# Software-pipelined macaron block (FFN, RoPE attention, FFN) over 16 batches with hand-written semaphores

A Trainium2 kernel in raw Bass, reviewed for correctness before it was run.

## The reference

~~~python
import numpy as np
import jax
import jax.numpy as jnp
def _softmax(x, axis=-1):
    return jax.nn.softmax(x, axis=axis)
def _gelu(x):
    return jax.nn.gelu(x, approximate=True)
def _silu(x):
    return jax.nn.silu(x)
def _sigmoid(x):
    return jax.nn.sigmoid(x)
def _layernorm(x, axis=-1, eps=1e-05):
    m = jnp.mean(x, axis=axis, keepdims=True)
    v = jnp.var(x, axis=axis, keepdims=True)
    return (x - m) / jnp.sqrt(v + eps)
def _scatter_add(tgt, idx, src, axis=0):
    return tgt.at[idx].add(src)
def _segment_sum(src, seg, n):
    return jax.ops.segment_sum(src, seg, n)
kernel_name = 'mk_macaron_d1_jaxref_r4_c60d41'
def setup_inputs(seed: int=0):
    np.random.seed(seed)
    _w = jnp.asarray
    def _L0_attn_setup():
        import jax, jax.numpy as jnp
        import numpy as np
        B, S, D, H = (4, 512, 256, 16)
        HD = D // H
        def rope(x):
            d = x.shape[-1]
            inv_freq = 1.0 / 10000.0 ** (jnp.arange(0, d, 2, dtype=jnp.float32) / d)
            pos = jnp.arange(x.shape[1], dtype=jnp.float32)
            ang = pos[:, None] * inv_freq[None, :]
            cos, sin = (jnp.cos(ang), jnp.sin(ang))
            x1, x2 = (x[..., 0::2], x[..., 1::2])
            r1 = x1 * cos - x2 * sin
            r2 = x1 * sin + x2 * cos
            return jnp.stack([r1, r2], axis=-1).reshape(x.shape)
        key = jax.random.key(seed)
        ks = jax.random.split(key, 9)
        s = 1.0 / np.sqrt(D)
        def lin(k):
            kw, kb = jax.random.split(k)
            W = jax.random.uniform(kw, (D, D), jnp.float32, -s, s)
            b = jax.random.uniform(kb, (D,), jnp.float32, -s, s)
            return (W, b)
        Wq, bq = lin(ks[0])
        Wk, bk = lin(ks[1])
        Wv, bv = lin(ks[2])
        W0, b0 = lin(ks[3])
        x = jax.random.normal(ks[4], (B, S, D), jnp.float32)
        return {'x': x, 'Wq': Wq, 'bq': bq, 'Wk': Wk, 'bk': bk, 'Wv': Wv, 'bv': bv, 'W0': W0, 'b0': b0}
    _L0_attn_in = _L0_attn_setup()
    def _L0_ffn_setup():
        import jax, jax.numpy as jnp
        import numpy as np
        B, T, D, H, R, N = (16, 256, 256, 64, 64, 8)
        key = jax.random.key(seed)
        ks = jax.random.split(key, 8)
        s = lambda k, shape, fan: jax.random.normal(k, shape, jnp.float32) / np.sqrt(fan)
        return {'x': jax.random.normal(ks[0], (B, T, D), jnp.float32), 'W_base': s(ks[1], (D, D), D), 'b_base': jnp.zeros((D,), jnp.float32), 'W_enc': s(ks[2], (N, D, H), D), 'b_enc': jnp.zeros((N, H), jnp.float32), 'W_dec': s(ks[3], (N, H, D), H), 'b_dec': jnp.zeros((N, D), jnp.float32), 'W_down': s(ks[4], (N, D, R), D), 'b_down': jnp.zeros((N, R), jnp.float32), 'W_up': s(ks[5], (N, R, D), R), 'b_up': jnp.zeros((N, D), jnp.float32), 'connected_idx': jnp.arange(N, dtype=jnp.int32)}
    _L0_ffn_in = _L0_ffn_setup()
    _d = {'L0_attn_x': _L0_attn_in['x'], 'L0_attn_Wq': _L0_attn_in['Wq'], 'L0_attn_bq': _L0_attn_in['bq'], 'L0_attn_Wk': _L0_attn_in['Wk'], 'L0_attn_bk': _L0_attn_in['bk'], 'L0_attn_Wv': _L0_attn_in['Wv'], 'L0_attn_bv': _L0_attn_in['bv'], 'L0_attn_W0': _L0_attn_in['W0'], 'L0_attn_b0': _L0_attn_in['b0'], 'L0_ffn_W_base': _L0_ffn_in['W_base'], 'L0_ffn_b_base': _L0_ffn_in['b_base'], 'L0_ffn_W_enc': _L0_ffn_in['W_enc'], 'L0_ffn_b_enc': _L0_ffn_in['b_enc'], 'L0_ffn_W_dec': _L0_ffn_in['W_dec'], 'L0_ffn_b_dec': _L0_ffn_in['b_dec'], 'L0_ffn_W_down': _L0_ffn_in['W_down'], 'L0_ffn_b_down': _L0_ffn_in['b_down'], 'L0_ffn_W_up': _L0_ffn_in['W_up'], 'L0_ffn_b_up': _L0_ffn_in['b_up'], 'L0_ffn_connected_idx': _L0_ffn_in['connected_idx']}
    _x0 = _d['L0_attn_x']
    _d['L0_attn_x'] = jax.random.normal(jax.random.fold_in(jax.random.key(seed), 1), (16, 512, 256), dtype=_x0.dtype)
    del _x0
    return _d
def reference(L0_attn_x, L0_attn_Wq, L0_attn_bq, L0_attn_Wk, L0_attn_bk, L0_attn_Wv, L0_attn_bv, L0_attn_W0, L0_attn_b0, L0_ffn_W_base, L0_ffn_b_base, L0_ffn_W_enc, L0_ffn_b_enc, L0_ffn_W_dec, L0_ffn_b_dec, L0_ffn_W_down, L0_ffn_b_down, L0_ffn_W_up, L0_ffn_b_up, L0_ffn_connected_idx):
    def _L0_attn_ref(x, Wq, bq, Wk, bk, Wv, bv, W0, b0):
        import jax, jax.numpy as jnp
        import numpy as np
        B, S, D, H = (4, 512, 256, 16)
        HD = D // H
        def rope(x):
            d = x.shape[-1]
            inv_freq = 1.0 / 10000.0 ** (jnp.arange(0, d, 2, dtype=jnp.float32) / d)
            pos = jnp.arange(x.shape[1], dtype=jnp.float32)
            ang = pos[:, None] * inv_freq[None, :]
            cos, sin = (jnp.cos(ang), jnp.sin(ang))
            x1, x2 = (x[..., 0::2], x[..., 1::2])
            r1 = x1 * cos - x2 * sin
            r2 = x1 * sin + x2 * cos
            return jnp.stack([r1, r2], axis=-1).reshape(x.shape)
        q = x @ Wq + bq
        k = x @ Wk + bk
        v = x @ Wv + bv
        q = rope(q)
        k = rope(k)
        b, s, _ = x.shape
        qh = q.reshape(b, s, H, HD).transpose(0, 2, 1, 3)
        kh = k.reshape(b, s, H, HD).transpose(0, 2, 1, 3)
        vh = v.reshape(b, s, H, HD).transpose(0, 2, 1, 3)
        scores = jnp.einsum('bhqd,bhkd->bhqk', qh, kh) / jnp.sqrt(jnp.float32(HD))
        attn = jax.nn.softmax(scores, axis=-1)
        out = jnp.einsum('bhqk,bhkd->bhqd', attn, vh)
        out = out.transpose(0, 2, 1, 3).reshape(b, s, D)
        return out @ W0 + b0
    def _L0_ffn_ref(x, W_base, b_base, W_enc, b_enc, W_dec, b_dec, W_down, b_down, W_up, b_up, connected_idx):
        import jax, jax.numpy as jnp
        import numpy as np
        B, T, D, H, R, N = (16, 256, 256, 64, 64, 8)
        base = jnp.einsum('btd,de->bte', x, W_base) + b_base
        h = jax.nn.relu(jnp.einsum('btd,ndh->nbth', x, W_enc) + b_enc[:, None, None, :])
        recon = jnp.einsum('nbth,nhd->nbtd', h, W_dec) + b_dec[:, None, None, :]
        losses = jnp.mean((recon - x[None]) ** 2, axis=(2, 3))
        top1 = jnp.argmin(losses, axis=0)
        adp = connected_idx[top1]
        Wd, bd = (W_down[adp], b_down[adp])
        Wu, bu = (W_up[adp], b_up[adp])
        mid = jax.nn.relu(jnp.einsum('btd,bdr->btr', x, Wd) + bd[:, None, :])
        adapter_out = jnp.einsum('btr,brd->btd', mid, Wu) + bu[:, None, :]
        return base + adapter_out
    x = L0_attn_x
    x = x + 0.5 * _L0_ffn_ref(_layernorm(x, axis=-1), L0_ffn_W_base, L0_ffn_b_base, L0_ffn_W_enc, L0_ffn_b_enc, L0_ffn_W_dec, L0_ffn_b_dec, L0_ffn_W_down, L0_ffn_b_down, L0_ffn_W_up, L0_ffn_b_up, L0_ffn_connected_idx)
    x = x + _L0_attn_ref(_layernorm(x, axis=-1), L0_attn_Wq, L0_attn_bq, L0_attn_Wk, L0_attn_bk, L0_attn_Wv, L0_attn_bv, L0_attn_W0, L0_attn_b0)
    x = x + 0.5 * _L0_ffn_ref(_layernorm(x, axis=-1), L0_ffn_W_base, L0_ffn_b_base, L0_ffn_W_enc, L0_ffn_b_enc, L0_ffn_W_dec, L0_ffn_b_dec, L0_ffn_W_down, L0_ffn_b_down, L0_ffn_W_up, L0_ffn_b_up, L0_ffn_connected_idx)
    return x
_drawn_inputs = setup_inputs
def setup_inputs(seed=0):
    import zlib
    import numpy as np
    out = dict(_drawn_inputs(seed))
    spreads = {'L0_ffn_b_base': (0.0, 0.1),
     'L0_ffn_b_enc': (0.0, 0.1),
     'L0_ffn_b_dec': (0.0, 0.1),
     'L0_ffn_b_down': (0.0, 0.1),
     'L0_ffn_b_up': (0.0, 0.1)}
    factors = {'L0_attn_Wq': 8.0,
     'L0_attn_bq': 8.0,
     'L0_attn_Wk': 8.0,
     'L0_attn_bk': 8.0,
     'L0_attn_bv': 3.463}
    for name, (base, spread) in spreads.items():
        noise = np.random.default_rng([zlib.crc32(name.encode()), seed]).standard_normal(out[name].shape)
        drawn = base * np.exp(spread * noise) if base else spread * noise
        out[name] = jnp.asarray(drawn.astype(out[name].dtype))
    for name, factor in factors.items():
        out[name] = (out[name] * factor).astype(out[name].dtype)
    return out
~~~

## The kernel

A first version; none has passed the check yet.

The kernel runs both adapter-selecting FFNs and the 16-head attention for 16 batches. It overlaps the attention of batch i with the first FFN and the projections of batch i+1 and with the second FFN of batch i-1. Every engine walks one shared `schedule`, and three PSUM banks rotate through `Turns`, so bank numbers and semaphore counts agree on all engines. Expert losses come from Gram matrices instead of explicit reconstructions, and attention scores use queries and keys split into three bf16 parts. The row maximum is subtracted inside the second score matmul by two extra contraction rows.

~~~python
from contextlib import ExitStack
import numpy as np
import concourse.bass as bass
from concourse import mybir
F32 = mybir.dt.float32
BF16 = mybir.dt.bfloat16
I32 = mybir.dt.int32
ALU = mybir.AluOpType
ACT = mybir.ActivationFunctionType
AX = mybir.AxisListType
B, S, D = 16, 512, 256
H, HD = 16, 16
N, R = 8, 64
T = S // 128
C = D // 128
G = H // 4
NP = N // 2
EPS = 1e-5
SCALE = 1.0 / 4.0
BLOCKS = 6
KB = BLOCKS * HD
Q_PARTS = (0, 0, 1, 0, 2, 1)
K_PARTS = (0, 1, 0, 2, 0, 1)
GT = D + 1 + R
CONST = dict(ident=128, cos=C * S, sin=C * S, half=N, less=N)
def constants():
    inv = (np.float32(1.0) / np.float32(10000.0) ** (np.arange(0, D, 2, dtype=np.float32) / np.float32(D)))
    ang = np.arange(S, dtype=np.float32)[:, None] * inv.astype(np.float32)[None, :]
    d = np.arange(D)
    cos = np.cos(ang)[:, d // 2].T.reshape(C, 128, S)
    sin = (np.sin(ang)[:, d // 2].T * np.where(d % 2, 1.0, -1.0)[:, None]).reshape(C, 128, S)
    n = np.arange(N)
    half = (np.arange(128)[:, None] // R == n[None, :] % 2)
    rows = [np.eye(128), *cos, *sin, half, np.tile(n - N, (128, 1))]
    return np.concatenate([r.astype(np.float32) for r in rows], axis=1)
class Batch:
    def __init__(self, number, odd, ahead=0):
        self.number, self.odd, self.ahead = number, odd % 2, ahead
    def __add__(self, d):
        return Batch(self.number + d, self.odd + d, self.ahead + d)
    def __sub__(self, d):
        return self + (-d)
class Signal:
    def __init__(self, sem, per, unit=1):
        self.sem, self.per, self.unit = sem, per, unit
    def at(self, b, event):
        value = (b.number * self.per + event + 1) * self.unit
        return self.sem, max(value, 0) if isinstance(value, int) else value
class Turns:
    def __init__(self, reads=None):
        self.taken, self.next, self.reads = [0, 0, 0], 0, reads
        self.last, self.iteration = [None, None, None], 0
    def take(self, i, reader):
        bank = self.next
        self.next = (bank + 1) % 3
        self.taken[bank] = self.taken[bank] + 1
        wait = None
        if reader:
            if self.last[bank]:
                signal, ahead, event, iteration = self.last[bank]
                wait = signal.at(i + (ahead + iteration - self.iteration), event)
            signal, batch, event = reader
            self.last[bank] = (signal, batch.ahead, event, self.iteration)
        return bank, self.taken[bank], wait
TAKES = dict(op=1, tr=C, en=1, gr=1, cost=1, dn=1, up=1, va=1, qk=1, mt=1, nt=1, ot=C)
def schedule(do, turns, i, now, old, new, load):
    turns.next = 0
    turns.iteration += 1
    p, n = i - 1, i + 1
    def step(name, *args):
        readers = turns.reads[name](*args) if turns.reads and name in TAKES else [None] * TAKES.get(name, 0)
        banks = [turns.take(i, reader) for reader in readers]
        if name in do:
            do[name](*args, *([banks] if banks else []))
    def dense(s, half):
        at = (s, half)
        if old:
            if at == (0, 0): step("op", p, 0)
            if at == (0, 1): step("op", p, 1)
            if at == (1, 0): step("ln", p, 1)
            if at == (3, 1): step("tr", p, 1)
            if at == (8, 1): step("en", p, 1, 0)
            if at == (9, 1): step("en", p, 1, 1)
            if at == (10, 1): step("en", p, 1, 2)
            if at == (11, 0): step("en", p, 1, 3)
            if at == (14, 1): step("gr", p, 1, 0)
            if at == (15, 1): step("gr", p, 1, 1)
            if at == (17, 0): step("gr", p, 1, 2)
            if at == (18, 0): step("gr", p, 1, 3)
            if at == (19, 0): step("cost", p, 1)
            if at == (19, 1): step("pick", p, 1)
            if at == (22, 0): step("dn", p, 1)
        if new:
            if at == (0, 0): step("ln", n, 0)
            if at == (1, 0): step("tr", n, 0)
            if at == (1, 1): step("en", n, 0, 0)
            if at == (2, 0): step("en", n, 0, 1)
            if at == (2, 1): step("en", n, 0, 2)
            if at == (3, 0): step("en", n, 0, 3)
            if at == (4, 0): step("gr", n, 0, 0)
            if at == (5, 0): step("gr", n, 0, 1)
            if at == (6, 0): step("gr", n, 0, 2)
            if at == (7, 0): step("gr", n, 0, 3)
            if at == (8, 0): step("cost", n, 0)
            if at == (8, 1): step("pick", n, 0)
            if at == (11, 1): step("dn", n, 0)
            if at == (12, 0): step("up", n, 0, 0)
            if at == (13, 0): step("up", n, 0, 1)
            if at == (13, 1): step("ln", n, 2)
            if at == (16, 0):
                step("tr", n, 2)
                step("qk", n, 0)
            if at == (16, 1): step("ro1", n, 0)
            if at == (17, 0): step("ro2", n, 0)
            if at == (17, 1): step("ro3", n, 0)
            for k, slot in ((1, 19), (2, 20), (3, 21)):
                if at == (slot, 0): step("qk", n, k)
                if at == (slot, 1): step("ro1", n, k)
                if at == (slot + 1, 0): step("ro2", n, k)
                if at == (slot + 1, 1): step("ro3", n, k)
        if load and at == (13, 1):
            step("load", i + 2)
        if now:
            if half == 1 and s in (4, 8, 12, 16): step("mt", i, s // 4 - 1)
            if at == (22, 0):
                for t in range(T):
                    step("nt", i, t)
        if at == (23, 0):
            if old: step("up", p, 1, 0)
            if new:
                step("va", n, 0)
                step("va", n, 1)
            if now: step("ot", i)
            if old: step("up", p, 1, 1)
            if old: step("store", p)
    for s in range(24):
        for half in (0, 1):
            if now:
                if 5 <= s < 21: step("s2", i, s - 5, half)
                if s < 16: step("s1", i, s, half)
                if half == 0 and 6 <= s < 22: step("pv", i, s - 6)
            dense(s, half)
def walk(engine, do, reads=None):
    turns = Turns(reads)
    def one(i, number, odd):
        schedule(do, turns, Batch(number, odd), now=0 <= i < B, old=1 <= i <= B, new=i + 1 < B, load=i + 2 < B)
    def known(i):
        one(i, i, i)
    if "load" in do:
        do["load"](Batch(0, 0))
    for i in (-1, 0, 1):
        known(i)
    per = Turns()
    for _ in range(2):
        schedule({}, per, Batch(2, 0), True, True, True, True)
    start, trips = list(turns.taken), (B - 4) // 2
    with engine.Fori(0, trips) as k:
        turns.taken = [start[x] + k * per.taken[x] for x in range(3)]
        one(2, k * 2 + 2, 0)
        one(3, k * 2 + 3, 1)
    turns.taken = [start[x] + trips * per.taken[x] for x in range(3)]
    for i in range(2 + 2 * trips, B + 1):
        known(i)
def macaron(nc, x_in, Wq, bq, Wk, bk, Wv, bv, W0, b0, W_base, b_base, W_enc, b_enc, W_dec, b_dec, W_down, b_down,
            W_up, b_up, connected_idx, const, out):
    with ExitStack() as ctx:
        def sb(name, shape, dt=F32):
            return ctx.enter_context(nc.sbuf_tensor(name, shape, dt))
        def sem(name):
            return ctx.enter_context(nc.semaphore(name))
        def sig(name, per, unit=1):
            return Signal(sem(name), per, unit)
        w_q, w_k, w_v, w_0, w_b = (sb(n, [128, C, D]) for n in ("w_q", "w_k", "w_v", "w_0", "w_b"))
        w_e = sb("w_e", [128, C, N, R])
        wd_all = sb("wd_all", [128, C, N, R])
        wu_all = sb("wu_all", [R + 1, N, D])
        gram_w = sb("gram_w", [128, NP, GT])
        bqk = sb("bqk", [128, 2, C])
        bd_t = sb("bd_t", [R, N])
        bd_sum = sb("bd_sum", [128, N])
        bdec = sb("bdec", [128, C, N])
        bv_bc, b0_bc = sb("bv_bc", [128, D]), sb("b0_bc", [128, D])
        be3 = sb("be3", [3, N * R], BF16)
        ones3 = sb("ones3", [3, 128], BF16)
        ones = sb("ones", [128, 128])
        cst = sb("cst", [128, sum(CONST.values())])
        ident_b = sb("ident_b", [128, 128], BF16)
        cidx = sb("cidx", [128, N])
        power = sb("power", [128, T, 1])
        ofs, v = 0, {}
        for name, width in CONST.items():
            v[name] = cst[:, ofs:ofs + width]
            ofs += width
        ident = v["ident"]
        xin = sb("xin", [128, T, D])
        x1 = [sb(f"x1_{o}", [128, T, D]) for o in range(2)]
        x2 = sb("x2", [128, T, D])
        xn = [sb(f"xn{s}", [128, T, D + 1 if s < 2 else D]) for s in range(2)]
        xn.append(sb("xn2", [128, T, D]))
        xT = [sb(f"xT{s}", [128, C, S]) for s in range(3)]
        stats, mv, rs = ([sb(f"{n}{s}", [128, T, w]) for s in range(3)] for n, w in (("st", 6), ("mv", 2), ("rs", 1)))
        h = [sb(f"h{f}", [128, T, N * R]) for f in range(2)]
        sx, sxx = ([sb(f"{n}{f}", [128, C]) for f in range(2)] for n in ("sx", "sxx"))
        r = [sb(f"r{f}", [128, NP]) for f in range(2)]
        z = [sb(f"z{f}", [128, N]) for f in range(2)]
        loss = [sb(f"loss{f}", [128, N]) for f in range(2)]
        tiny = [sb(f"tiny{f}", [128, 4]) for f in range(2)]
        key = [sb(f"key{f}", [128, 2, N]) for f in range(2)]
        adapter = [sb(f"adapter{f}", [128, 1], I32) for f in range(2)]
        zt = [sb(f"zt{f}", [128, C, N]) for f in range(2)]
        wd = [sb(f"wd{f}", [128, C, R]) for f in range(2)]
        wu = [sb(f"wu{f}", [R + 1, D]) for f in range(2)]
        bdn = [sb(f"bdn{f}", [R, 1]) for f in range(2)]
        mid = [sb(f"mid{f}", [R + 1, S]) for f in range(2)]
        qb = [sb(f"qb{k}", [128, S]) for k in range(2)]
        qs = [sb(f"qs{k}", [128, S]) for k in range(2)]
        parts = [sb(f"parts{k}", [128, 3, S], BF16) for k in range(2)]
        stack = [[sb(f"stack{o}{a}", [KB + 2, H, S], BF16) for a in range(2)] for o in range(2)]
        va = sb("va", [128, T, H, 32])
        mx = sb("mx", [128, 2, 4 * T])
        mx2 = sb("mx2", [128, 2, 2, 4 * T], BF16)
        mT = sb("mT", [2 * 4 * T, 2, 128], BF16)
        pr = sb("pr", [128, 2, 4, S])
        raw = sb("raw", [128, G, S])
        rz = sb("rz", [128, 2, H])
        on = xn[2]
        oT = xT[2]
        scratch = [[nc.dram_tensor(f"scratch{o}{k}", [8, HD, 3, S], BF16, kind="Internal").ap() for k in range(4)]
                   for o in range(2)]
        ps = ctx.enter_context(nc.psum_tensor("ps", [128, 8, 512], F32))
        bank1, bank2, bank_o, dn_bank = ps[:, 0:2, :], ps[:, 2:4, :], ps[:, 4, :], ps[:, 5:8, :]
        full = [sem(f"full{x}") for x in range(3)]
        x_loaded = sig("x_loaded", 1, 16)
        stored = sig("stored", 1, 16)
        st_done = [sig(f"st_done{s}", T) for s in range(3)]
        mv_done = [sig(f"mv_done{s}", T) for s in range(3)]
        rs_done = [sig(f"rs_done{s}", 1) for s in range(3)]
        eps_done = [sig(f"eps_done{s}", 1) for s in range(3)]
        xn_done = [sig(f"xn_done{s}", T) for s in range(3)]
        xT_done = [sig(f"xT_done{s}", C) for s in range(3)]
        h_done = [sig(f"h_done{f}", T) for f in range(2)]
        r_done = [sig(f"r_done{f}", NP) for f in range(2)]
        z_step = [sig(f"z_step{f}", 7) for f in range(2)]
        loss_done = [sig(f"loss_done{f}", 1) for f in range(2)]
        pick = [sig(f"pick{f}", 6) for f in range(2)]
        sel = [sig(f"sel{f}", 3) for f in range(2)]
        mid_done = [sig(f"mid_done{f}", 1) for f in range(2)]
        up_done = [sig(f"up_done{f}", 2) for f in range(2)]
        b0_done = sig("b0_done", 1)
        qb_done = sig("qb_done", 4)
        sh_done = sig("sh_done", 4)
        cos_done = sig("cos_done", 4)
        sin_done = sig("sin_done", 4)
        rope_done = sig("rope_done", 4)
        hi_done = sig("hi_done", 4)
        rest_done = sig("rest_done", 4)
        mi_done = sig("mi_done", 4)
        lo_done = sig("lo_done", 4)
        put_done = [sig(f"put_done{k}", 1, 16) for k in range(4)]
        stacked = [sig(f"stacked{k}", 1, 16 * BLOCKS) for k in range(4)]
        va_done = sig("va_done", 2)
        s1_full = sig("s1_full", H * T)
        mx_done = sig("mx_done", H * T)
        mxh_done = sig("mxh_done", G)
        mxl_done = sig("mxl_done", G)
        mT_done = sig("mT_done", G)
        mq_done = [sig(f"mq_done{k}", G // 2, 32) for k in range(2)]
        s2_full = sig("s2_full", H * T)
        ex_done = sig("ex_done", H * T)
        pv_done = sig("pv_done", G * T)
        raw_done = sig("raw_done", G)
        rz_done = sig("rz_done", T)
        on_done = sig("on_done", T)
        oT_done = sig("oT_done", C)
        x2_done = sig("x2_done", 2)
        passed = sem("passed")
        s_load = sem("s_load")
        s_row = sem("s_row")
        s_wt = sem("s_wt")
        s_v = sem("s_v")
        s_parts = sem("s_parts")
        s_dec = sem("s_dec")
        s_ready = sem("s_ready")
        reads = dict(
            op=lambda b, half: [(x2_done, b, half)], tr=lambda b, s: [(xT_done[s], b, c) for c in range(C)],
            en=lambda b, f, t: [(h_done[f], b, t)], gr=lambda b, f, p: [(r_done[f], b, p)],
            cost=lambda b, f: [(loss_done[f], b, 0)], dn=lambda b, f: [(mid_done[f], b, 0)],
            up=lambda b, f, half: [(up_done[f], b, half)], va=lambda b, half: [(va_done, b, half)],
            qk=lambda b, k: [(qb_done, b, k)], mt=lambda b, g: [(mT_done, b, g)], nt=lambda b, t: [(on_done, b, t)],
            ot=lambda b: [(oT_done, b, c) for c in range(C)])
        SP_LOADS = 25
        block = ctx.enter_context(nc.Block())
        @block.sync
        def _(sp):
            def bring(dst, src):
                sp.dma_start(dst, src).then_inc(s_load, 16)
            with nc.allow_non_contiguous_dma(reason="small bias columns, once"):
                bring(cst[:], const)
                for w, a in ((w_q, Wq), (w_k, Wk), (w_v, Wv), (w_0, W0), (w_b, W_base)):
                    bring(w[:], a.rearrange("(c p) n -> p c n", p=128))
                for c in range(C):
                    bring(w_e[:, c], W_enc[:, 128 * c:128 * c + 128, :].rearrange("n p r -> p n r"))
                    bring(wd_all[:, c], W_down[:, 128 * c:128 * c + 128, :].rearrange("n p r -> p n r"))
                    bring(bdec[:, c], b_dec[:, 128 * c:128 * c + 128].rearrange("n p -> p n"))
                    bring(bqk[:, 0, c:c + 1], bq[128 * c:128 * c + 128].unsqueeze(1))
                    bring(bqk[:, 1, c:c + 1], bk[128 * c:128 * c + 128].unsqueeze(1))
                bring(wu_all[0:R], W_up.rearrange("n r d -> r n d"))
                bring(wu_all[R:R + 1], b_up.unsqueeze(0))
                bring(h[0][:, 0:2, :].rearrange("p a (b c) -> p (a b) c", c=D), W_dec.rearrange("(a b) r d -> (b r) a d", b=2))
                bring(bd_t[:], b_down.rearrange("n r -> r n"))
                bring(bv_bc[:], bv.partition_broadcast(128))
                bring(b0_bc[:], b0.partition_broadcast(128))
                bring(x2[R:R + 1, 0, :], b_base.unsqueeze(0))
                bring(x1[0][0:1, 0:2, :], b_enc.rearrange("(o a) r -> o a r", o=1).rearrange("o (a b) r -> o a (b r)", a=2))
                bring(cidx[:].bitcast(I32), connected_idx.partition_broadcast(128))
            sp.wait_ge(s_parts, 1)
            for n in range(3):
                sp.dma_start(be3[n:n + 1, :], parts[0][0:1, n, :]).then_inc(s_row, 16)
            x_view = x_in.rearrange("b (t p) d -> b p t d", p=128)
            o_view = out.rearrange("b (t p) d -> b p t d", p=128)
            def load(b):
                sp.wait_ge(*up_done[0].at(b - 1, 1))
                sp.dma_start(xin[:], x_view[b.number]).then_inc(x_loaded.sem, 16)
            def store(b):
                sp.wait_ge(*up_done[1].at(b, 1))
                sp.dma_start(o_view[b.number], x2[:]).then_inc(stored.sem, 16)
            def maxima(b, g, _):
                sp.wait_ge(*mT_done.at(b, g))
                for n in range(2):
                    sp.dma_start(stack[b.odd][0][KB + n:KB + n + 1, 4 * g:4 * g + 4, :].rearrange("p a (t k) -> p (a t) k", k=128),
                                 mT[16 * n:16 * n + 16, g % 2, :]).then_inc(mq_done[g % 2].sem, 16)
            def stack_up(b, k):
                sp.wait_ge(*lo_done.at(b, k))
                sp.wait_ge(*ex_done.at(b - 2, H * T - 1))
                sp.dma_start(scratch[b.odd][k].rearrange("h d a n -> (h d) a n"), parts[k % 2][:]).then_inc(put_done[k].sem, 16)
                sp.wait_ge(*put_done[k].at(b, 0))
                for j, part in enumerate((Q_PARTS, K_PARTS)[k % 2]):
                    sp.dma_start(stack[b.odd][k % 2][HD * j:HD * j + HD, 8 * (k // 2):8 * (k // 2) + 8, :],
                                 scratch[b.odd][k][:, :, part, :].rearrange("h d n -> d h n")).then_inc(stacked[k].sem, 16)
            walk(sp, dict(load=load, store=store, mt=maxima, ro3=stack_up))
            sp.wait_ge(*stored.at(Batch(B - 1, 1), 0))
        @block.tensor
        def _(pe):
            pe.wait_ge(s_load, 16 * SP_LOADS)
            w_dec = h[0][:, 0:2, :].rearrange("p a (b c) -> p (a b) c", c=D)
            for p in range(NP):
                for c in range(C):
                    last = pe.transpose(ps[:, c, 128 * p:128 * p + 128], w_dec[:, p, 128 * c:128 * c + 128], ident)
            last.then_inc(s_wt, 1)
            pe.wait_ge(s_dec, 1)
            for p in range(NP):
                for c in range(C):
                    w = h[1][:, c, 128 * p:128 * p + 128]
                    last = pe.matmul(ps[:, 2 + p, 0:128], w, w, start=(c == 0), stop=(c == C - 1))
                for c in range(C):
                    w = h[1][:, c, 128 * p:128 * p + 128]
                    last = pe.matmul(ps[:, 6, 8 * p:8 * p + N], w, bdec[:, c, :], start=(c == 0), stop=(c == C - 1))
            last.then_inc(s_wt, 1)
            pe.wait_ge(s_ready, 1)
            pe.wait_ge(s_row, 48)
            def take(turn):
                bank, _, last = turn
                if last:
                    pe.wait_ge(*last)
                return dn_bank[:, bank, :], full[bank]
            def s1(b, hd, half):
                if half == 0 and hd % 8 == 0:
                    pe.wait_ge(*stacked[2 * (hd // 8)].at(b, 0))
                    pe.wait_ge(*stacked[2 * (hd // 8) + 1].at(b, 0))
                for t in range(2 * half, 2 * half + 2):
                    pe.wait_ge(*mx_done.at(b, T * hd + t - 2))
                    pe.matmul(bank1[:, t % 2, :], stack[b.odd][0][0:KB, hd, 128 * t:128 * t + 128],
                              stack[b.odd][1][0:KB, hd, :], start=True, stop=True).then_inc(s1_full.sem, 1)
            def s2(b, n, half):
                g, t = divmod(n, T)
                if half == 0 and t == 0:
                    pe.wait_ge(*mq_done[g % 2].at(b, g // 2))
                for a in range(2 * half, 2 * half + 2):
                    pe.wait_ge(*ex_done.at(b, 4 * n + a - 2))
                    pe.matmul(bank2[:, a % 2, :], stack[b.odd][1][:, 4 * g + a, 128 * t:128 * t + 128],
                              stack[b.odd][0][:, 4 * g + a, :], start=True, stop=True).then_inc(s2_full.sem, 1)
            def pv(b, n):
                g, t = divmod(n, T)
                if n == 0:
                    pe.wait_ge(*va_done.at(b, 1))
                if t == 0:
                    pe.wait_ge(*raw_done.at(b, g - 1))
                pe.wait_ge(*ex_done.at(b, 4 * n + 3))
                for a in range(4):
                    last = pe.matmul(bank_o[32 * a:32 * a + 32, :], va[:, t, 4 * g + a, :], pr[:, n % 2, a, :],
                                     start=(t == 0), stop=(t == T - 1))
                last.then_inc(pv_done.sem, 1)
            def maxima(b, g, banks):
                bank, done = take(banks[0])
                pe.wait_ge(*mxl_done.at(b, g))
                pe.transpose(bank[0:32, 0:64].bitcast(BF16), mx2[:, g % 2, :, :].rearrange("p a b -> p (a b)"),
                             ident_b[:]).then_inc(done, 1)
            def transposed(b, s, banks):
                for c in range(C):
                    bank, done = take(banks[c])
                    pe.wait_ge(*xn_done[s].at(b, T - 1))
                    for t in range(T):
                        last = pe.transpose(bank[:, 128 * t:128 * t + 128], xn[s][:, t, 128 * c:128 * c + 128], ident)
                    last.then_inc(done, 1)
            def encode(b, f, t, banks):
                bank, done = take(banks[0])
                if t == 0:
                    pe.wait_ge(*xT_done[f].at(b, C - 1))
                pe.matmul(bank, ones3[:], be3[:], start=True, stop=False)
                for c in range(C):
                    last = pe.matmul(bank, xT[f][:, c, 128 * t:128 * t + 128], w_e[:, c].rearrange("p n r -> p (n r)"),
                                     start=False, stop=(c == C - 1))
                last.then_inc(done, 1)
            def gram(b, f, p, banks):
                bank, done = take(banks[0])
                if p == 0:
                    pe.wait_ge(*h_done[f].at(b, T - 1))
                for t in range(T):
                    pe.matmul(bank[:, 0:D + 1], h[f][:, t, 128 * p:128 * p + 128], xn[f][:, t, :],
                              start=(t == 0), stop=(t == T - 1), skip_group_check=True)
                    for e in range(2):
                        hh = h[f][:, t, 128 * p + R * e:128 * p + R * e + R]
                        last = pe.matmul(bank[R * e:R * e + R, D + 1:GT], hh, hh, start=False, stop=(t == T - 1),
                                         skip_group_check=True)
                last.then_inc(done, 1)
            def cost(b, f, banks):
                bank, done = take(banks[0])
                pe.wait_ge(*z_step[f].at(b, 6))
                pe.matmul(bank[:, 0:N], ones[:], z[f][:], start=True, stop=True).then_inc(done, 1)
            def down(b, f, banks):
                bank, done = take(banks[0])
                pe.wait_ge(*sel[f].at(b, 2))
                for c in range(C):
                    last = pe.matmul(bank[0:R, :], wd[f][:, c, :], xT[f][:, c, :], start=(c == 0), stop=(c == C - 1))
                last.then_inc(done, 1)
            def up(b, f, half, banks):
                bank, done = take(banks[0])
                for t in range(2 * half, 2 * half + 2):
                    o = bank[:, D * (t % 2):D * (t % 2) + D]
                    for c in range(C):
                        pe.matmul(o, xT[f][:, c, 128 * t:128 * t + 128], w_b[:, c, :], start=(c == 0), stop=False)
                    if t == 0:
                        pe.wait_ge(*mid_done[f].at(b, 0))
                    last = pe.matmul(o, mid[f][:, 128 * t:128 * t + 128], wu[f][:], start=False, stop=True)
                last.then_inc(done, 1)
            def project(b, k, banks):
                bank, done = take(banks[0])
                if k == 0:
                    pe.wait_ge(*xT_done[2].at(b, C - 1))
                w, m = (w_q, w_k)[k % 2], k // 2
                for c in range(C):
                    last = pe.matmul(bank, w[:, c, 128 * m:128 * m + 128], xT[2][:, c, :], start=(c == 0), stop=(c == C - 1))
                last.then_inc(done, 1)
            def values(b, half, banks):
                bank, done = take(banks[0])
                for t in range(2 * half, 2 * half + 2):
                    for c in range(C):
                        last = pe.matmul(bank[:, D * (t % 2):D * (t % 2) + D], xT[2][:, c, 128 * t:128 * t + 128],
                                         w_v[:, c, :], start=(c == 0), stop=(c == C - 1))
                last.then_inc(done, 1)
            def natural(b, t, banks):
                bank, done = take(banks[0])
                if t == 0:
                    pe.wait_ge(*raw_done.at(b, G - 1))
                for g in range(G):
                    last = pe.transpose(bank[:, 128 * g:128 * g + 128], raw[:, g, 128 * t:128 * t + 128], ident)
                last.then_inc(done, 1)
            def out_transposed(b, banks):
                for c in range(C):
                    bank, done = take(banks[c])
                    pe.wait_ge(*on_done.at(b, T - 1))
                    for t in range(T):
                        last = pe.transpose(bank[:, 128 * t:128 * t + 128], on[:, t, 128 * c:128 * c + 128], ident)
                    last.then_inc(done, 1)
            def out_project(b, half, banks):
                bank, done = take(banks[0])
                if half == 0:
                    pe.wait_ge(*oT_done.at(b, C - 1))
                for t in range(2 * half, 2 * half + 2):
                    for c in range(C):
                        last = pe.matmul(bank[:, D * (t % 2):D * (t % 2) + D], oT[:, c, 128 * t:128 * t + 128],
                                         w_0[:, c, :], start=(c == 0), stop=(c == C - 1))
                last.then_inc(done, 1)
            walk(pe, dict(s1=s1, s2=s2, pv=pv, mt=maxima, tr=transposed, en=encode, gr=gram, cost=cost, dn=down,
                          up=up, qk=project, va=values, nt=natural, ot=out_transposed, op=out_project), reads)
        @block.scalar
        def _(act):
            act.wait_ge(s_ready, 1)
            def filled(turn):
                bank, n, _ = turn
                act.wait_ge(full[bank], n)
                return dn_bank[:, bank, :]
            def s2(b, n, half):
                if half == 0:
                    act.wait_ge(*pv_done.at(b, n - 2))
                for a in range(2 * half, 2 * half + 2):
                    act.wait_ge(*s2_full.at(b, 4 * n + a))
                    act.activation(pr[:, n % 2, a, :], bank2[:, a % 2, :], ACT.Exp, scale=SCALE).then_inc(ex_done.sem, 1)
            def pv(b, n):
                g, t = divmod(n, T)
                if t == T - 1:
                    if g == 0:
                        act.wait_ge(*on_done.at(b - 1, T - 1))
                    act.wait_ge(*pv_done.at(b, n))
                    act.copy(raw[:, g, :], bank_o).then_inc(raw_done.sem, 1)
            def maxima(b, g, banks):
                bank = filled(banks[0])
                act.wait_ge(*mq_done[g % 2].at(b, g // 2 - 1))
                act.copy(mT[:, g % 2, :], bank[0:32, 0:64].bitcast(BF16)).then_inc(mT_done.sem, 1)
            def transposed(b, s, banks):
                for c in range(C):
                    if s < 2:
                        if c == 0:
                            act.wait_ge(*z_step[s].at(b - 1, 6))
                            act.wait_ge(*up_done[s].at(b - 1, 1))
                        bank = filled(banks[c])
                        act.activation(xT[s][:, c, :], bank, ACT.Identity, accum_out=sx[s][:, c:c + 1])
                        act.activation(bank, bank, ACT.Square, accum_out=sxx[s][:, c:c + 1]).then_inc(xT_done[s].sem, 1)
                    else:
                        if c == 0:
                            act.wait_ge(*x2_done.at(b - 2, 1))
                        bank = filled(banks[c])
                        act.copy(xT[s][:, c, :], bank).then_inc(xT_done[s].sem, 1)
            def encode(b, f, t, banks):
                if t == 0:
                    act.wait_ge(*r_done[f].at(b - 1, NP - 1))
                bank = filled(banks[0])
                act.activation(h[f][:, t, :], bank, ACT.Relu).then_inc(h_done[f].sem, 1)
            def down(b, f, banks):
                bank = filled(banks[0])
                act.wait_ge(*sel[f].at(b, 1))
                act.activation(mid[f][0:R, :], bank[0:R, :], ACT.Relu, bias=bdn[f][:, 0:1]).then_inc(mid_done[f].sem, 1)
            def project(b, k, banks):
                bank = filled(banks[0])
                act.wait_ge(*lo_done.at(b, k - 2))
                act.activation(qb[k % 2][:], bank, ACT.Identity, bias=bqk[:, k % 2, k // 2:k // 2 + 1])\
                   .then_inc(qb_done.sem, 1)
            def high(b, k):
                act.wait_ge(*(put_done[k - 2].at(b, 0) if k >= 2 else put_done[k + 2].at(b - 1, 0)))
                act.wait_ge(*rope_done.at(b, k))
                act.copy(parts[k % 2][:, 0, :], qb[k % 2][:]).then_inc(hi_done.sem, 1)
            def middle(b, k):
                act.wait_ge(*rest_done.at(b, k))
                act.copy(parts[k % 2][:, 1, :], qb[k % 2][:]).then_inc(mi_done.sem, 1)
            def out_transposed(b, banks):
                for c in range(C):
                    if c == 0:
                        behind = isinstance(b.number, int) and b.number == B - 1
                        act.wait_ge(*va_done.at(b if behind else b + 1, 1))
                    bank = filled(banks[c])
                    act.copy(oT[:, c, :], bank).then_inc(oT_done.sem, 1)
            walk(act, dict(s2=s2, pv=pv, mt=maxima, tr=transposed, en=encode, dn=down, qk=project,
                           ro2=high, ro3=middle, ot=out_transposed))
        @block.vector
        def _(dve):
            steps = [0]
            def link(ins):
                steps[0] += 1
                ins.then_inc(s_v, 1)
                dve.wait_ge(s_v, steps[0])
            dve.wait_ge(s_load, 16 * SP_LOADS)
            w_dec = h[0][:, 0:2, :].rearrange("p a (b c) -> p (a b) c", c=D)
            be, be_rest = (x1[o][0:1, 0:2, :].rearrange("p a b -> p (a b)") for o in range(2))
            dve.tensor_copy(parts[0][0:1, 0, :], be).then_inc(s_v, 1)
            steps[0] += 1
            dve.wait_ge(s_v, steps[0])
            link(dve.tensor_tensor(be_rest, be, parts[0][0:1, 0, :], ALU.subtract))
            link(dve.tensor_copy(parts[0][0:1, 1, :], be_rest))
            dve.tensor_tensor(parts[0][0:1, 2, :], be_rest, parts[0][0:1, 1, :], ALU.subtract).then_inc(s_parts, 1)
            link(dve.tensor_scalar(bdec[:], bdec[:], -2.0, None, ALU.mult))
            sq = key[0]
            link(dve.tensor_tensor(sq[:], bdec[:], bdec[:], ALU.mult))
            link(dve.tensor_tensor(bd_sum[:], sq[:, 0, :], sq[:, 1, :], ALU.add))
            link(dve.tensor_scalar(bd_sum[:], bd_sum[:], S / 4.0, None, ALU.mult))
            link(dve.tensor_copy(z[0][:], cidx[:].bitcast(I32)))
            link(dve.tensor_scalar(z[1][:], z[0][:], 0.0, float(N), ALU.is_lt, ALU.mult))
            link(dve.tensor_tensor(z[0][:], z[0][:], z[1][:], ALU.add))
            link(dve.tensor_scalar(cidx[:], z[0][:], 0.0, float(N - 1), ALU.max, ALU.min))
            link(dve.tensor_tensor(wu_all[R:R + 1], wu_all[R:R + 1],
                                   x2[R:R + 1, 0:1, :].to_broadcast([1, N, D]), ALU.add))
            link(dve.tensor_copy(ident_b[:], ident))
            link(dve.memset(ones[:], 1.0))
            link(dve.memset(power[:], -0.5))
            link(dve.memset(ones3[:], 1.0))
            for o in range(2):
                link(dve.memset(xn[o][:, :, D:D + 1], 1.0))
                link(dve.memset(mid[o][R:R + 1, :], 1.0))
                link(dve.memset(stack[o][1][KB:KB + 2, :, :], -1.0))
            link(dve.memset(va[:, :, :, HD:2 * HD], 1.0))
            link(dve.tensor_scalar(gram_w[:, :, 0:D], w_dec, -2.0, None, ALU.mult))
            dve.wait_ge(s_wt, 1)
            link(dve.tensor_copy(h[1][:, 0, :], ps[:, 0, :]))
            dve.tensor_copy(h[1][:, 1, :], ps[:, 1, :]).then_inc(s_dec, 1)
            dve.wait_ge(s_wt, 2)
            for p in range(NP):
                for e in range(2):
                    q = slice(R * e, R * e + R)
                    link(dve.tensor_scalar(gram_w[q, p, D:D + 1], ps[q, 6, 10 * p + e:10 * p + e + 1], -1.0, None, ALU.mult))
                    link(dve.tensor_copy(gram_w[q, p, D + 1:GT], ps[q, 2 + p, R * e:R * e + R]))
            dve.tensor_copy(power[:], power[:]).then_inc(s_ready, 1)
            def filled(turn):
                bank, n, _ = turn
                dve.wait_ge(full[bank], n)
                return dn_bank[:, bank, :]
            def s1(b, hd, half):
                for t in range(2 * half, 2 * half + 2):
                    e = T * (hd % 4) + t
                    dve.wait_ge(*s1_full.at(b, T * hd + t))
                    dve.tensor_reduce(mx[:, hd // 4 % 2, e:e + 1], bank1[:, t % 2, :], AX.X, ALU.max).then_inc(mx_done.sem, 1)
            def maxima(b, g, _):
                dve.wait_ge(*mT_done.at(b, g - 2))
                dve.wait_ge(*mx_done.at(b, 4 * T * (g + 1) - 1))
                dve.tensor_copy(mx2[:, g % 2, 0, :], mx[:, g % 2, :]).then_inc(mxh_done.sem, 1)
                dve.wait_ge(*mxh_done.at(b, g))
                dve.tensor_tensor(mx2[:, g % 2, 1, :], mx[:, g % 2, :], mx2[:, g % 2, 0, :], ALU.subtract)\
                   .then_inc(mxl_done.sem, 1)
            def normalise(b, s):
                src = (xin, x2, x1[b.odd])[s]
                if s == 2:
                    dve.wait_ge(*oT_done.at(b - 2, C - 1))
                dve.wait_ge(*(x_loaded.at(b, 0), x2_done.at(b, 1), up_done[0].at(b, 1))[s])
                for t in range(T):
                    dve.bn_stats(stats[s][:, t, :], src[:, t, :]).then_inc(st_done[s].sem, 1)
                for t in range(T):
                    dve.wait_ge(*st_done[s].at(b, t))
                    dve.sem_inc(passed, 1)
                    dve.bn_aggr(mv[s][:, t, :], stats[s][:, t, :]).then_inc(mv_done[s].sem, 1)
                dve.wait_ge(*rs_done[s].at(b, 0))
                for t in range(T):
                    dve.tensor_scalar(xn[s][:, t, 0:D], src[:, t, :], mv[s][:, t, 0:1], rs[s][:, t, :],
                                      ALU.subtract, ALU.mult).then_inc(xn_done[s].sem, 1)
            def gram(b, f, p, banks):
                if p == 0:
                    dve.wait_ge(*z_step[f].at(b - 1, 0))
                bank = filled(banks[0])
                dve.tensor_tensor_reduce(bank[:, 0:GT], bank[:, 0:GT], gram_w[:, p, :], 1.0, 0.0, ALU.mult, ALU.add,
                                         r[f][:, p:p + 1]).then_inc(r_done[f].sem, 1)
            def cost(b, f, banks):
                bank = filled(banks[0])
                dve.tensor_copy(loss[f][:], bank[:, 0:N]).then_inc(loss_done[f].sem, 1)
            def choose(b, f):
                step, t = pick[f], tiny[f]
                dve.wait_ge(*loss_done[f].at(b, 0))
                dve.tensor_reduce(t[:, 0:1], loss[f][:], AX.X, ALU.min).then_inc(step.sem, 1)
                dve.wait_ge(*step.at(b, 0))
                dve.scalar_tensor_tensor(out=key[f][:, 0, :], in0=loss[f][:], scalar=t[:, 0:1], in1=v["less"],
                                         op0=ALU.is_equal, op1=ALU.mult).then_inc(step.sem, 1)
                dve.wait_ge(*step.at(b, 1))
                dve.tensor_reduce(t[:, 1:2], key[f][:, 0, :], AX.X, ALU.min).then_inc(step.sem, 1)
                dve.wait_ge(*step.at(b, 2))
                dve.scalar_tensor_tensor(out=key[f][:, 1, :], in0=v["less"], scalar=t[:, 1:2], in1=cidx[:],
                                         op0=ALU.is_equal, op1=ALU.mult).then_inc(step.sem, 1)
                dve.wait_ge(*step.at(b, 3))
                dve.tensor_reduce(t[:, 2:3], key[f][:, 1, :], AX.X, ALU.add).then_inc(step.sem, 1)
                dve.wait_ge(*step.at(b, 4))
                dve.tensor_copy(adapter[f][:], t[:, 2:3]).then_inc(step.sem, 1)
            def up(b, f, half, banks):
                bank = filled(banks[0])
                src, dst = ((xin, x1[b.odd]), (x2, x2))[f]
                q = slice(2 * half, 2 * half + 2)
                dve.scalar_tensor_tensor(out=dst[:, q, :], in0=bank.rearrange("p (t d) -> p t d", d=D), scalar=0.5,
                                         in1=src[:, q, :], op0=ALU.mult, op1=ALU.add).then_inc(up_done[f].sem, 1)
            def values(b, half, banks):
                if half == 0:
                    dve.wait_ge(*pv_done.at(b - 1, G * T - 1))
                bank = filled(banks[0])
                dve.tensor_tensor(va[:, 2 * half:2 * half + 2, :, 0:HD], bank.rearrange("p (t h d) -> p t h d", t=2, d=HD),
                                  bv_bc[:].rearrange("p (h d) -> p h d", d=HD).unsqueeze(1).to_broadcast([128, 2, H, HD]),
                                  ALU.add).then_inc(va_done.sem, 1)
            def swap(b, k):
                dve.wait_ge(*qb_done.at(b, k))
                dve.sem_inc(passed, 1)
                dve.stream_shuffle(qs[k % 2][:], qb[k % 2][:], [e ^ 1 for e in range(32)]).then_inc(sh_done.sem, 1)
                dve.wait_ge(*sh_done.at(b, k))
                dve.tensor_tensor(qs[k % 2][:], qs[k % 2][:], v["sin"][:, S * (k // 2):S * (k // 2) + S], ALU.mult).then_inc(sin_done.sem, 1)
            def low(b, k):
                dve.wait_ge(*mi_done.at(b, k))
                dve.tensor_tensor(parts[k % 2][:, 2, :], qb[k % 2][:], parts[k % 2][:, 1, :], ALU.subtract)\
                   .then_inc(lo_done.sem, 1)
            def natural(b, t, banks):
                if t == 0:
                    dve.wait_ge(*oT_done.at(b - 1, C - 1))
                rows = filled(banks[0]).rearrange("p (h e) -> p h e", e=32)
                dve.reciprocal(rz[:, t % 2, :], rows[:, :, HD]).then_inc(rz_done.sem, 1)
                dve.wait_ge(*rz_done.at(b, t))
                dve.tensor_tensor(on[:, t, :].rearrange("p (h d) -> p h d", d=HD), rows[:, :, 0:HD],
                                  rz[:, t % 2, :].unsqueeze(2).to_broadcast([128, H, HD]), ALU.mult).then_inc(on_done.sem, 1)
            def out_project(b, half, banks):
                if half == 0:
                    dve.wait_ge(*stored.at(b - 1, 0))
                    dve.wait_ge(*b0_done.at(b, 0))
                bank = filled(banks[0])
                q = slice(2 * half, 2 * half + 2)
                dve.tensor_tensor(x2[:, q, :], bank.rearrange("p (t d) -> p t d", d=D), x1[b.odd][:, q, :], ALU.add)\
                   .then_inc(x2_done.sem, 1)
            walk(dve, dict(s1=s1, mt=maxima, ln=normalise, gr=gram, cost=cost, pick=choose, up=up, va=values,
                           ro1=swap, ro3=low, nt=natural,
                           op=out_project))
        @block.gpsimd
        def _(pool):
            pool.wait_ge(s_ready, 1)
            def deviations(b, s):
                pool.wait_ge(*mv_done[s].at(b, T - 1))
                pool.sem_inc(passed, 1)
                pool.tensor_scalar(rs[s][:], mv[s][:, :, 1:2], EPS, None, ALU.add).then_inc(eps_done[s].sem, 1)
                pool.wait_ge(*eps_done[s].at(b, 0))
                pool.tensor_tensor(rs[s][:], rs[s][:], power[:], ALU.pow).then_inc(rs_done[s].sem, 1)
                if s == 2:
                    pool.wait_ge(*xn_done[2].at(b, T - 1))
                    x = x1[b.odd]
                    pool.tensor_tensor(x[:], x[:], b0_bc[:].unsqueeze(1).to_broadcast([128, T, D]), ALU.add)\
                        .then_inc(b0_done.sem, 1)
            def rotate(b, k):
                q = qb[k % 2]
                pool.wait_ge(*sh_done.at(b, k))
                pool.tensor_tensor(q[:], q[:], v["cos"][:, S * (k // 2):S * (k // 2) + S], ALU.mult).then_inc(cos_done.sem, 1)
                pool.wait_ge(*cos_done.at(b, k))
                pool.wait_ge(*sin_done.at(b, k))
                pool.tensor_tensor(q[:], q[:], qs[k % 2][:], ALU.add).then_inc(rope_done.sem, 1)
            def rest(b, k):
                q = qb[k % 2]
                pool.wait_ge(*hi_done.at(b, k))
                pool.tensor_tensor(q[:], q[:], parts[k % 2][:, 0, :], ALU.subtract).then_inc(rest_done.sem, 1)
            def cost(b, f, _):
                zs = z_step[f]
                pool.wait_ge(*r_done[f].at(b, NP - 1))
                pool.tensor_tensor(z[f][:].rearrange("p (a e) -> p a e", e=2), r[f][:].unsqueeze(2).to_broadcast([128, NP, 2]),
                                   v["half"].rearrange("p (a e) -> p a e", e=2), ALU.mult).then_inc(zs.sem, 1)
                pool.wait_ge(*xT_done[f].at(b, C - 1))
                for c in range(C):
                    pool.sem_inc(passed, 1)
                    pool.tensor_scalar(zt[f][:, c, :], bdec[:, c, :], sx[f][:, c:c + 1], None, ALU.mult).then_inc(zs.sem, 1)
                for c in range(C):
                    pool.wait_ge(*zs.at(b, 2 + c))
                    pool.tensor_tensor(z[f][:], z[f][:], zt[f][:, c, :], ALU.add).then_inc(zs.sem, 1)
                pool.wait_ge(*zs.at(b, 4))
                pool.tensor_tensor(z[f][:], z[f][:], bd_sum[:], ALU.add).then_inc(zs.sem, 1)
                pool.wait_ge(*zs.at(b, 5))
                pool.sem_inc(passed, 1)
                pool.tensor_scalar(z[f][:], z[f][:], sxx[f][:, 0:1], sxx[f][:, 1:2], ALU.add, ALU.add).then_inc(zs.sem, 1)
            def choose(b, f):
                pool.wait_ge(*pick[f].at(b, 5))
                pool.wait_ge(*up_done[f].at(b - 1, 1))
                pool.sem_inc(passed, 1)
                n = pool.value_load(adapter[f][0:1, 0:1], min_val=0, max_val=N - 1)
                pool.tensor_copy(wd[f][:], wd_all[:, :, bass.ds(n, 1), :].rearrange("p c o r -> p c (o r)"))\
                    .then_inc(sel[f].sem, 1)
                pool.tensor_copy(bdn[f][:], bd_t[:, bass.ds(n, 1)]).then_inc(sel[f].sem, 1)
                pool.tensor_copy(wu[f][:], wu_all[:, bass.ds(n, 1), :].rearrange("p o d -> p (o d)")).then_inc(sel[f].sem, 1)
            walk(pool, dict(ln=deviations, ro1=rotate, ro2=rest, cost=cost, pick=choose))
_INS = ["L0_attn_x", "L0_attn_Wq", "L0_attn_bq", "L0_attn_Wk", "L0_attn_bk", "L0_attn_Wv", "L0_attn_bv", "L0_attn_W0",
        "L0_attn_b0", "L0_ffn_W_base", "L0_ffn_b_base", "L0_ffn_W_enc", "L0_ffn_b_enc", "L0_ffn_W_dec", "L0_ffn_b_dec",
        "L0_ffn_W_down", "L0_ffn_b_down", "L0_ffn_W_up", "L0_ffn_b_up", "L0_ffn_connected_idx"]
def kernel(**inputs):
    import concourse.bacc as bacc
    from concourse.bass_utils import run_bass_kernel_spmd
    nc = bacc.Bacc("TRN2", target_bir_lowering=False, num_devices=1, dynamic_dma_scratch_size=1024)
    arrays, args = {}, []
    for name, a in [(n, inputs[n]) for n in _INS] + [("const", constants())]:
        a = np.ascontiguousarray(a)
        arrays[f"in_{name}_dram"] = a
        args.append(nc.dram_tensor(f"in_{name}_dram", a.shape, mybir.dt.from_np(a.dtype), kind="ExternalInput").ap())
    args.append(nc.dram_tensor("out_0_dram", (B, S, D), F32, kind="ExternalOutput").ap())
    macaron(nc, *args)
    r = run_bass_kernel_spmd(nc, [arrays], core_ids=[0])
    return r.results[0]["out_0_dram"]
~~~

## The check

The check is the build for the chip, then a run in the instruction-level simulator with its race detector on. The run must end, and the outputs must be finite and agree with the reference within bounds. The ways it can end:

A. it passes
B. a data race: two accesses to the same memory (SBUF, PSUM or DRAM) that nothing orders, a PSUM bank conflict among them
C. a semaphore race: a wait that different increments can meet, or an increment or clear that is not ordered with a wait and can change what the wait sees
D. deadlock or hang: instructions wait on each other for ever, whether the build finds the cycle, the simulator stops, or the run times out
E. NaN or inf turns up in an output or on the way
F. wrong values: finite, but they differ from the reference by more than the check allows
G. a read of memory that was never written or still holds another tile's data, or an access out of bounds
H. the build refuses the kernel: no space, an operand or instruction that the hardware rules do not allow, or a check of the builder such as low-precision accumulation
I. the chip stops the program with an error

## The review, before the run

**Rotating banks.** All five walks call `take` in the same order, and the three score-and-value bank groups lie apart from `dn_bank`. Each PE function increments `full[bank]` once per take. PE waits for the bank's previous reader through `signal.at(i + (ahead + iteration - self.iteration), event)`.
- The first loop trip inherits its state from i=1, whose four flags are all true, as in the steady state. `turns.next = 0` restarts each iteration, so the inherited offsets hold on every trip.
- After six trips the code continues at i=14 with `start + trips * per`. That is correct.
- `nt` releases on `on_done`, after both DVE reads. `tr` releases after the in-place Square.

**Score banks.** `mx_done.at(b, T * hd + t - 2)` and `ex_done.at(b, 4 * n + a - 2)` guard two-deep rings. Event -2 maps to event 62 of the previous batch. `bank_o` is guarded by `raw_done.at(b, g - 1)`, and `pr` by `pv_done.at(b, n - 2)`.

**Shared buffers.** `on = xn[2]` and `oT = xT[2]` deserve suspicion.
- `normalise(b, 2)` waits for `oT_done(b-2)`, so PE has finished with the old `on`.
- `natural` writes `on` after a `full` count that follows PE's read of `xn[2]`.
- ACT's `oT` write waits for `va_done(b+1, 1)`, the last reader of `xT[2]`. At b=15 the `behind` branch avoids waiting for batch 16.
- At i=15 there is no `tr n 2`, but PE's `ot` follows its `op`, so the previous `oT` has been read.

**Stack and scratch.** `stack_up` waits for `ex_done(b-2, 63)`. That follows the PE waits on `stacked`, so it covers both the stack slots and the DRAM scratch of batch b-2. Scratch is read only after `put_done`. The `parts` slots are released by `put_done[k-2]`, or by `put_done[k+2]` of the previous batch.

**DMA counts.**
- 25 loads are issued: 1+5+10+9.
- `stacked` uses 6×16=96 and `mq_done` uses 2×16=32, and both are waited on as full totals. The next increments on each follow PE's earlier wait through the projection or `mT_done` chain.
- `x_loaded`, `stored` and `put_done` have one transfer in flight each.
- `passed` is never waited on.

**Deadlock.** Every wait names an earlier step, or an earlier link within the same step. Examples are `mv_done`, `rs_done`, `xn_done`, `b0_done`, and `va` before `ot`. Waits before the first batch clamp to 0.

**Same-engine reads after writes.** Statistics, `key`, `tiny`, `rz`, `mx2`, `z` and the RoPE products each have a wait. The preamble uses `link`.

**PSUM bits.** In `gram`, the 257-column matmul with `start` clears the bank on all four quadrants. The 64-row `hh` matmuls then overwrite at t=0 and accumulate later. The four `pv` groups occupy separate quadrants. The Trainium skill's page "PSUM — Partial Sum Buffer" says clearing is per bank and quadrant, so both patterns hold. `pv` has no `skip_group_check`, which leaves a small risk.

**Values.**
- The loss terms are -2W·x, +2W·b (index 8p+2p+e = 10p+e), WWᵀ, -2b·Σx, S·b² from `S / 4.0` on (-2b)², and Σx².
- Ties pick the smallest index through `less`.
- RoPE signs, head mapping, the Z column and `SCALE` match the reference.
- A rounded maximum cancels because Z uses the same exponentials.

**Initialisation.** All 98 stack rows, all 32 `va` columns and all 321 `gram_w` columns are written before use.

**Space.** The tensors sum to about 223.8 KB per partition. The limit is 229,376 bytes less the 1,024 bytes of requested scratch, so some 4 KB remains.

**Least trusted.** The `maxima` transfer has destination `[1,16,128]` and source `[16,128]`, and needs the builder to accept the leading one. Pool's `ALU.pow`, and the indexing of DRAM by a loop expression in `x_view[b.number]`, also rest on builder support. No ordering gap was found.

Chances: A 66%, B 7%, C 3%, D 4%, E 1%, F 5%, G 3%, H 10%, I 1%.

Forecast: A

## The result

The version passed the check.

## Why

One run is shown, and it passed. The reasons below come from reading the code. No run with a wait removed or a line changed is shown, so every slip named here is not run.

**Rotating banks.** PE reuses a bank of `dn_bank` only after the wait stored in `self.last[bank]`. The loop body is emitted once, so its first half carries waits derived from i=1, yet it must serve all six trips. That works because i=1 has all four flags true, like i=2 to 13, and `turns.next = 0` starts every iteration at bank 0, so iterations with the same steps use the same bank sequence. The counts continue through `start[x] + k * per.taken[x]`. Peeling only -1 and 0 would have left i=0, which has no `old` steps, as the source of those waits.

**Aliased buffers.** `on = xn[2]` and `oT = xT[2]` each hold two values per iteration.
- The write to `oT` waits for `va_done` of batch b+1, the last reader of `xT[2]`. PE's own order points the same way: PE issues `values` before the `ot` transposes, and `filled` waits for those transposes. With the wait on batch b instead, the order would rest on PE completing its matmuls in program order.
- At b=15 the `behind` branch is needed, because no `va` step of batch 16 exists. Without it ACT would wait for ever.
- The next `normalise(b, 2)` waits for `oT_done.at(b - 2, C - 1)`, so PE has finished with `on`.

**RoPE in place.** Pool multiplies `qb` by the cosine in place while DVE needs the old values for the swap. `pool.wait_ge(*sh_done.at(b, k))` puts the shuffle first. Waiting on `qb_done` there would be a race.

**DMA signals.** `stacked` counts six transfers as 96 and `mq_done` counts two as 32, and readers wait for the full totals. The next group of increments is reached only through a later PE step, a projection or a maxima transpose, that follows PE's earlier wait. The `scratch` readback follows `sp.wait_ge(*put_done[k].at(b, 0))`.

**PSUM accumulation.** In `gram`, the 257-column matmul with `start=(t == 0)` covers all 128 partitions, so it clears the bits of the whole bank before the `hh` products, which never set `start`. Issuing `hh` first would break this. In `up`, the group for one `t` ends before the next one starts in the same bank. Swapping the `t` and `c` loops would let the second start clear the first group's bits in mid-sum.

**Staging.** `parts[0]`, `x1`, `x2` and `h` carry set-up data before their real use.
- The copies into `be3` read `parts[0]`. PE waits for `s_row` 48 before its first projection, and ACT's write to `parts[0]` follows that projection.
- `b_base` is placed at `x2[R:R+1, 0, :]`, so both inputs of the bias add start at partition 64. The Trainium skill's page "VectorE: DVE Perf Modes" says the back end refuses a `tensor_tensor` whose SBUF inputs start on different partitions.

**Space.** The SBUF tensors come to 223,824 bytes per partition. With `dynamic_dma_scratch_size=1024` taken from 229,376, some 4 KB is left. A 16 KiB scratch would leave about 212,800, and the kernel would not fit.

**Values.** The second score product uses `stack` rows 96 and 97: -1 on the key side and the maximum's two bf16 pieces on the query side. Rounding of the maximum shifts a whole row alike, and the ones columns of `va` sum the same exponentials, so it cancels.

The evidence does not settle the error margin, how close the expert losses lie, or whether every wait is necessary. It shows that the builder took the `maxima` transfer, the dynamic batch index and Pool's `ALU.pow`.

## On a chip

By the code, `pick` takes an exact minimum of fp32 sums, so a near tie between experts could choose another adapter on a chip. Nothing shown gives the gap between the losses, and no chip run is shown.

## The review in hindsight

The forecast of A was right. The step that decided it was checking the pipeline at its seams. The review verified that i=1 has the same four flags as the steady state, that counts resume at i=14 from `start + trips * per`, and that `behind` covers b=15. It then followed the two aliases `on` and `oT` to their last readers.

Its space count was also worth the work: about 223.8 KB against a limit that depends on the reduced scratch size.

There is one real gap. The ordering of the set-up phase got little attention beyond "The preamble uses `link`." That does not cover the cross-engine reuse: SP's copies out of `parts[0]` into `be3` are ordered before ACT's later writes through PE's `s_row` wait and the PE steps that follow it, the first projection among them. The partition-64 staging of `b_base` was not examined either. Both are sound, but the review did not close them by a line of code.

Its doubts about what the builder would take (the `maxima` shapes, `ALU.pow`, the dynamic index) did not come true. Ten per cent on H was a fair size for them.

## What to carry to other kernels

When a loop body is emitted once but takes its waits from a peeled iteration, check that the peeled iteration runs the same steps as the steady state, and check the first and last batches separately. When a buffer is aliased for two values, name the last reader of each value and the wait that covers it. On trn2 a matmul that starts a group clears the written bits of the whole bank on the quadrants it writes, so where groups share a bank and a quadrant, check that each finishes before the next starts, or that the groups use disjoint columns and only the first matmul issued there sets the start, over all the quadrants they use. Groups in different quadrants of one bank, like the four of `pv`, do not clear each other's bits.
